# A change to a kernel

A Trainium2 kernel in raw Bass. Each change is traced through the code before it is run; then its result is given, and at the end why.

## The inputs

From the reference program:

~~~python
kernel_name = 'mk_gnn_ffn_d2_gnn_r8_078fe2'
~~~

The reference program's inputs, by name, type and shape:

~~~text
x: float32 [6250, 256]
src: int32 [106250]
dst: int32 [106250]
edge_weight: float32 [106250]
edge_weight1: float32 [106250, 1]
L0_gnn_W: float32 [256, 512]
L0_gnn_b: float32 [256]
L0_ffn_Wg: float32 [256, 8]
L0_ffn_bg: float32 [8]
L0_ffn_bias: float32 [8]
L0_ffn_W1: float32 [8, 256, 512]
L0_ffn_b1: float32 [8, 512]
L0_ffn_W2: float32 [8, 512, 256]
L0_ffn_b2: float32 [8, 256]
L1_gnn_Wp: float32 [128, 256]
L1_gnn_bp: float32 [128]
L1_gnn_W1: float32 [256, 128]
L1_gnn_b1: float32 [256]
L1_gnn_W2: float32 [256, 128]
L1_gnn_b2: float32 [256]
L1_ffn_router_w: float32 [8, 256]
L1_ffn_w1: float32 [8, 256, 256]
L1_ffn_b1: float32 [8, 256]
L1_ffn_w2: float32 [8, 256, 256]
L1_ffn_b2: float32 [8, 256]
~~~

## The kernel

This version passes the check below. Parts that the changes do not touch are left out, as marked.

~~~python
import numpy as np
import concourse.bass as bass
from concourse import mybir
from contextlib import ExitStack
F32 = mybir.dt.float32
BF16 = mybir.dt.bfloat16
F16 = mybir.dt.float16
I32 = mybir.dt.int32
ALU = mybir.AluOpType
ACT = mybir.ActivationFunctionType
AX = mybir.AxisListType.X
RMAX = bass.bass_isa.ReduceOp.max
P = 128
D = 256
KD = D // P
NX = 8
SUB = 4
T = SUB * P
GE = SUB * P
W = 40
SMALL = 13
LAG = 2
# ... lines 23 to 29 stand in the diff
TINY = 2.0 ** -40
# ... lines 31 to 38 left out
        first, last = ENDS[layer]
# ... lines 40 to 43 left out
        self.NT = len(self.B)
        self.T = [b * P for b in self.B]
# ... lines 46 to 48 left out
        self.NG = -(-e // GE)
        self.END = [min(self.NG, -(-((s + w) * e) // (n * GE)) + LAG) for s, w in zip(self.S, self.T)]
        self.END[-1] = self.NG
        self.NB = [-(-b // 2) for b in self.B]
        self.CB = [sum(self.NB[:t]) for t in range(self.NT + 1)]
        self.NF = -(-self.NPAD // T)
    def stage(self, g):
        return next(t for t in range(self.NT) if g < self.END[t])
    def groups(self, t):
        return range(self.END[t - 1] if t else 0, self.END[t])
def build_program(nc, a, n_nodes, n_edges):
    shapes = [Shape(n_nodes, n_edges, i) for i in range(2)]
    sh = shapes[0]
    NG, NPAD, NF = sh.NG, sh.NPAD, sh.NF
# ... lines 63 to 66 left out
    x2_d = nc.dram_tensor("x2_d", (NPAD, D), F32, kind="Internal").ap()
# ... lines 68 to 70 left out
    def rows(l, dram, t):
        return dram[l.ST[t]:l.ST[t] + l.TT[t], :].rearrange("(s p) d -> p s d", p=P)
    ctx = ExitStack()
    def sb(name, shape, dt=F32):
        return ctx.enter_context(nc.sbuf_tensor(name, shape, dt))
    def sem(name):
        return ctx.enter_context(nc.semaphore(name))
    def rep(x, axis, n):
        x = x.unsqueeze(axis)
        return x.broadcast_to([n if k == axis else d for k, d in enumerate(x.shape)])
    def wait(eng, s, value):
        if value > 0:
            eng.wait_ge(s, value)
# ... lines 84 to 88 left out
        def link(self, ins):
            self.n += 1
            ins.then_inc(self.sem, 1)
            self.eng.wait_ge(self.sem, self.n)
    with ctx:
        ident = sb("ident", [P, P])
        ident_b = sb("ident_b", [P, P], BF16)
        ident_h = sb("ident_h", [P, P], F16)
        ones_h = sb("ones_h", [P, P], F16)
# ... lines 98 to 100 left out
        spread = sb("spread", [3 * NX, NX, P], BF16)
        partmask = sb("partmask", [CP * NX, 3])
# ... lines 103 to 123 left out
        b2s = [sb(f"b2s{i}", [CP * NX, D], BF16) for i in range(2)]
# ... lines 125 to 134 left out
        RING = [4, 8]
        ring = sb("ring", [P, RING[0] * SUB * D])
# ... lines 137 to 144 left out
        oh0 = ohv[:, 0:4 * SUB * W].rearrange("p (r k n) -> p r k n", r=4, k=SUB)
        ohw0 = ohv[:, 4 * SUB * W:12 * SUB * W].rearrange("p (r k c n) -> p r k c n", r=4, k=SUB, c=2)
        ohw1 = ohbuf[:, :].rearrange("p (r k n) -> p r k n", r=8, k=SUB)
# ... lines 148 to 151 left out
        aggs = sb("aggs", [P, KD, T])
# ... lines 153 to 165 stand in the diff
        t0st = sb("t0st", [P, XR, 6])
# ... lines 167 to 170 left out
        stats = [sb(f"stats{i}", [P, SUB, 6]) for i in range(2)]
# ... lines 172 to 178 left out
        m4 = sb("m4", [P, 4, SUB])
# ... lines 180 to 208 stand in the diff
        s_ext = sem("extremes_ready")
# ... lines 210 to 222 left out
        class Layer:
            def __init__(self, i):
                def s(name):
                    return sem(f"l{i}_{name}")
# ... lines 227 to 242 left out
                self.xnT_ready = s("xnT_ready")
# ... lines 244 to 256 stand in the diff
                self.w2_loaded = s("w2_loaded")
# ... lines 258 to 260 left out
                self.scales_ready = s("scales_ready")
# ... lines 262 to 269 stand in the diff
                self.fb_gathered = [s(f"fb_gathered{k}") for k in range(-(-NF // 4))]
# ... lines 271 to 291 left out
                self.table, self.seed_d = (table0, table1)[i], (seed0_d, seed1_d)[i]
# ... lines 293 to 307 stand in the diff
                steps = [[] for _ in range(self.M * self.NT + 2)]
                self.begun = [[] for _ in range(4)]
                for t in range(1, self.NT):
                    turns = self.place(t)
                    gs = list(self.groups(t))
# ... lines 313 to 328 left out
            def at(self, t, n):
                k = self.M * t + n
                return self.steps[k] if k >= 0 else []
            def raw(self, k, n=1):
# ... lines 333 to 344 stand in the diff
        s_hraw, s_hT = sem("hT_summed"), sem("hT_ready")
        s_hps, s_hp = sem("hp_summed"), sem("hp_ready")
        s_hTw, s_hpw = sem("hT_stored"), sem("hp_stored")
        block = ctx.enter_context(nc.Block())
        def flat(x):
            return x.rearrange("p s d -> p (s d)")
# ... lines 351 to 355 left out
        def _(sp):
# ... lines 357 to 367 left out
                sp.dma_start(t0v[:, i * XR:(i + 1) * XR, :], stg[i % 2]).then_inc(s_t0w[i % 2], 16)
# ... lines 369 to 375 stand in the diff
                t0_load(i)
# ... lines 377 to 401 left out
            def general_store(l):
                with sp.If(flag):
                    with sp.Fori(0, NF) as u:
                        sp.wait_ge(l.fb_tile, u + 1)
                        sp.dma_start(l.seed_d[:, :, bass.ds(u * T, T)],
                            acc[:, 0:l.parts, 0:T]).then_inc(l.fb_stored, 16)
            def seed_load(l, u):
                o, n = l.ST[u], l.TT[u]
                with sp.If(flag):
                    sp.wait_ge(l.seed_wanted, u + 1)
                    sp.dma_start(acc[:, 0:l.parts, 0:n], l.seed_d[:, :, o:o + n]).then_inc(l.seed_loaded, 16)
            def inputs(l, u):
                if l.i == 0:
                    wait(sp, l.featT_summed, 2 * u)
                    sp.dma_start(feat[:, 0:l.BT[u], :], rows(l, table0, u)).then_inc(l.feat_loaded, 16)
                    src = a["x"]
                else:
                    wait(sp, l.lin_summed, l.CB[u])
                    sp.dma_start(hTl[:, 0:l.TT[u]], hT_d[:, l.ST[u]:l.ST[u] + l.TT[u]]).then_inc(l.feat_loaded, 16)
                    src = x2_d
# ... lines 422 to 439 stand in the diff
            general_store(L[0])
            for l, results in ((L[0], results0), (L[1], results1)):
                if l.i == 1:
                    b2_load(l)
                    general_store(l)
                    sp.wait_ge(L[0].out_stored, 16 * L[0].NT)
                    sp.wait_ge(s_hTw, 16 * L[0].NT)
# ... lines 447 to 517 left out
        def _(pe):
# ... lines 519 to 521 left out
            mm = pe.matmul
            def general_sums(l):
                with pe.If(flag):
                    for u in range(NF):
                        with pe.Fori(0, ET) as j:
# ... lines 527 to 529 left out
                            if l.i == 0:
                                for h in range(KD):
                                    for m, (x, y) in enumerate(PARTS):
# ... lines 533 to 542 stand in the diff
            def sum_first(l, gs):
# ... lines 544 to 573 stand in the diff
                e, c, x = n // l.HC, n % l.HC, xnT[t % 2]
                wait(pe, l.hid_active, l.M * t + n - 1)
                for k in range(KD):
                    for m, (i, j) in enumerate(PARTS):
# ... lines 578 to 617 stand in the diff
                                        ident[:, :])
                last.then_inc(then, 1)
# ... lines 620 to 661 left out
            def normed_transposed(l, u):
                pe.wait_ge(l.xn_ready, u + 1)
                for k in range(KD):
                    to_features(l, xn, u, k, k, l.xnT_summed)
            def logits(l, u):
                pe.wait_ge(l.xnT_ready, 2 * u + 2)
                for s in range(l.BT[u]):
                    for k in range(KD):
                        for m, (i, j) in enumerate(PARTS):
                            last = mm(psM[0][:, s * NX:(s + 1) * NX],
# ... lines 672 to 682 stand in the diff
                    sum_first(l, [g])
# ... lines 684 to 686 left out
                for _ in linear(l, 0):
                    pass
# ... lines 689 to 702 stand in the diff
                    for n in range(l.M):
                        if n + 2 < l.M:
# ... lines 705 to 717 stand in the diff
                                to_features(l, xn2, t - 1, 0, 0, s_x2Ts)
                                to_features(l, xn2, t - 1, 1, 1, s_x2Ts)
# ... lines 720 to 731 left out
                        if n == l.at_lin + 1:
                            next(products, None)
                        if n == l.at_norm:
# ... lines 735 to 744 stand in the diff
                    to_features(l, xn2, l.NT - 1, 1, 1, s_x2Ts)
# ... lines 746 to 748 left out
        def _(dve):
            link = Chain(dve, s_dve).link
            tt_, ts_ = dve.tensor_tensor, dve.tensor_scalar
# ... lines 752 to 836 left out
            def scales(l):
# ... lines 838 to 851 left out
                link(ts_(l.wgh[:, 0, :, :], l.wg[:, :, :], l.s_wg, None, ALU.mult))
                dve.scalar_tensor_tensor(l.wgh[:, 1, :, :], l.wg[:, :, :], l.s_wg, l.wgh[:, 0, :, :],
# ... lines 854 to 860 stand in the diff
                    link(tt_(b2f, b2f, b2p[k], ALU.subtract))
                link(ts_(b2p[0], b2p[0], partmask[:, 0:1], None, ALU.mult))
# ... lines 863 to 866 left out
                dve.sem_inc(l.scales_ready, 1)
            def matrix_low(l, k):
                dve.wait_ge(l.w_hi, k + 1)
                dve.scalar_tensor_tensor(l.part(k, 1), l.raw(k), l.s_w1 if k < NX else l.s_w2,
                                         l.part(k, 0), ALU.mult, ALU.subtract).then_inc(l.w_lo, 1)
            flag = dve.value_load(flag_i[0:1, 0:1], min_val=0, max_val=1)
            def general_windows(l):
                per = l.parts_made * ET + 2
                d2 = flat(dst_f[:, :, :])
                with dve.If(flag):
                    dve.memset(fb_off[:, :], 0.0).then_inc(l.fb_chain, 1)
                    dve.sem_inc(l.fb_used, 1)
                    with dve.Fori(0, NF) as u:
                        dve.wait_ge(l.fb_chain, u * per + 1)
                        dve.memset(acc[:, 0:l.parts, 0:T], 0.0).then_inc(l.fb_chain, 1)
                        with dve.Fori(0, ET) as j:
# ... lines 883 to 889 left out
                            if l.i == 0:
                                w2 = wpair[:, bass.ds(j, 1), :].rearrange("p o c -> p (o c)")
# ... lines 892 to 897 left out
                            else:
                                ts_(hid[0][:, :], iota[:, :], fb_d[:, 0:1], w1_s[:, bass.ds(j, 1)],
# ... lines 900 to 906 stand in the diff
                            hold(dve)
                        dve.wait_ge(l.fb_chain, u * per + l.parts_made * ET + 2)
                        ts_(fb_off[:, :], fb_off[:, :], float(T), None, ALU.add).then_inc(l.fb_chain, 1)
                        dve.sem_inc(l.fb_tile, 1)
# ... lines 911 to 914 left out
            def onehots(l, gs):
                for g in gs:
                    q = g % l.OB
                    wait(dve, l.group_summed, g - l.OB + 1)
                    d = rep(drel[:, g, :], 2, W)
                    i = rep(iota[:, 0:W], 1, SUB)
                    if l.i == 0:
                        link(tt_(oh0[:, q, :, :], i, d, ALU.is_equal))
                        tt_(ohw0[:, q, :, :, :], rep(oh0[:, q, :, :], 2, 2),
                            rep(wpair[:, g * SUB:(g + 1) * SUB, :], 3, W), ALU.mult)\
                            .then_inc(l.onehot_ready, 1)
                    else:
                        link(tt_(ohw1[:, q, :, :], i, d, ALU.is_equal))
                        tt_(ohw1[:, q, :, :], ohw1[:, q, :, :],
                            rep(w1_s[:, g * SUB:(g + 1) * SUB], 2, W), ALU.mult).then_inc(l.onehot_ready, 1)
            regs = {}
            def window_columns(l, g):
                n = min(4, NG - g)
                _, vals = nc.values_load_multi_w_load_instructions(
# ... lines 934 to 937 left out
            def add_windows(l, gs):
# ... lines 939 to 949 stand in the diff
                dve.wait_ge(l.window_added, l.END[u])
                hold(dve)
                with dve.If(flag):
                    dve.sem_inc(l.seed_wanted, 1)
                    dve.wait_ge(l.seed_loaded, 16 * u + 16)
                    hold(dve)
                wait(dve, l.lin_summed, l.CB[u])
                if l.i == 0:
                    deg = acc[:, 2, 0:n]
                    link(ts_(deg, deg, 1.0, wscl[:, 1:2], ALU.max, ALU.mult))
                    for k in range(l.BT[u]):
                        part = deg[:, k * P:(k + 1) * P]
# ... lines 962 to 976 left out
            def biased(l, u):
                dve.wait_ge(l.xin_loaded, 16 * u + 16)
# ... lines 979 to 985 stand in the diff
                last.then_inc(then, 1)
            def ln_apply(out, x, i, b, then):
                link(dve.reciprocal(rs[i][:, 0:b], sd[i][:, 0:b]))
                for s in range(b):
                    last = ts_(out[:, s, :], x[:, s, :], mv[i][:, s, 0:1], rs[i][:, s:s + 1],
# ... lines 991 to 999 stand in the diff
                    p = psM[b][:, 0:(v.stop - v.start) * D].rearrange("p (s d) -> p s d", d=D)
                    link(tt_(r[:, v, :], p, xin[:, v, :], ALU.add))
                    for s in range(v.start, v.stop):
                        last = dve.bn_stats(stats[0][:, s, :], r[:, s, :])
                    link(last)
# ... lines 1005 to 1022 stand in the diff
                ps = psM[0][:, 0:b * NX].rearrange("p (s e) -> p s e", s=b)
# ... lines 1024 to 1030 left out
                tt_(lgd[:, 0:b, :], g, rep(m4[:, 0, 0:b], 2, NX), ALU.subtract).then_inc(l.logits_taken, 1)
            def gate_weights(l, u):
                dve.wait_ge(l.exp_done, u + 1)
                b = l.BT[u]
                e, p = ex[:, 0:b, :], pr[:, 0:b, :]
                sums, inv = m4[:, 1, 0:b], m4[:, 2, 0:b]
                if l.i == 0:
                    key = lg[:, 0:b, :]
                else:
                    key = p
                    link(dve.reduce_sum(sums, e, AX))
                    link(dve.reciprocal(inv, sums))
                    link(tt_(p, e, rep(inv, 2, NX), ALU.mult))
                other = rep(key, 2, NX)
                own = rep(key, 3, NX)
                gtb, eqb = gt[:, 0:b, :, :], eq[:, 0:b, :, :]
                tt_(gtb, other, own, ALU.is_gt)
                link(tt_(eqb, other, own, ALU.is_equal))
                low = rep(lower[:, :], 1, b)
# ... lines 1050 to 1056 stand in the diff
                if l.i == 0:
                    yield
                link(tt_(cb, mb, (e if l.i == 0 else p), ALU.mult))
                link(dve.reduce_sum(sums, cb, AX))
# ... lines 1061 to 1076 stand in the diff
                    dve.wait_ge(l.xnT_copied, 2 * u + k + 1)
# ... lines 1078 to 1111 stand in the diff
                    onehots(l, [g])
# ... lines 1113 to 1125 left out
                def begin(k):
                    if k < 4:
                        onehots(l, l.begun[k])
                    if k:
                        add_windows(l, l.begun[k - 1])
# ... lines 1131 to 1138 left out
                normed_low(l, 0)
# ... lines 1140 to 1167 stand in the diff
                            taking = take(l, t + 1)
                        if n >= l.at_take:
# ... lines 1170 to 1172 left out
                        if n == l.at_lin + 1:
                            adding = residual(l, t + 1)
# ... lines 1175 to 1183 left out
                        if n == l.at_gate + 2:
                            weighing = gate_weights(l, t + 1)
# ... lines 1186 to 1192 left out
        def _(act):
# ... lines 1194 to 1217 left out
            def take_root(l, u):
                act.wait_ge(l.agg_ready, u + 1)
                f(aggs[:, 1, 0:l.TT[u]], aggs[:, 0, 0:l.TT[u]], ACT.Sqrt).then_inc(l.agg_root, 1)
            def feat_copied(l, u):
                wait(act, l.lin_summed, l.CB[u])
                wait(act, s_hraw, u - 1)
# ... lines 1224 to 1227 left out
            def deviation(l, u):
                act.wait_ge(l.ln_stats, u + 1)
                root(0, l.BT[u], l.ln_sd)
            def normed_copied(l, u):
                for k in range(KD):
                    act.wait_ge(l.xnT_summed, 2 * u + k + 1)
                    f(xnT[u % 2][:, 0, k, 0:l.TT[u]], psM[k][:, 0:l.TT[u]], ACT.Copy, scale=XS)\
                        .then_inc(l.xnT_copied, 1)
# ... lines 1236 to 1264 stand in the diff
            def result_copied(tt):
                act.wait_ge(L[0].lin_summed, L[0].CB[min(tt + 2, L[0].NT)])
                for k in range(KD):
                    act.wait_ge(s_x2Ts, 2 * tt + k + 1)
                    f(x2T[:, k, 0:L[0].TT[tt]], psM[k][:, 0:L[0].TT[tt]], ACT.Copy).then_inc(s_x2T, 1)
            def projected(tt):
                act.wait_ge(s_hraw, tt + 1)
                wait(act, s_hTw, 16 * tt)
                wait(act, s_hps, tt)
                f(hT[:, 0:L[0].TT[tt]], psM[0][:, 0:L[0].TT[tt]], ACT.Relu, bias=bp[:, :]).then_inc(s_hT, 1)
            def squared(tt):
                act.wait_ge(s_hps, tt + 1)
                wait(act, s_hpw, 16 * tt)
                f(flat(hp[:, 0:L[0].BT[tt], :]), psM[1][:, 0:L[0].TT[tt]], ACT.Square).then_inc(s_hp, 1)
            act.wait_ge(s_wl, 16 * SMALL)
            for l in L:
# ... lines 1281 to 1292 left out
                normed_copied(l, 0)
# ... lines 1294 to 1300 stand in the diff
                    for n in range(l.M):
                        if n + 1 < l.M:
                            active(l, t, n + 1)
# ... lines 1304 to 1311 stand in the diff
                            if n == 7:
# ... lines 1313 to 1325 left out
                        if n == l.at_norm + 1:
# ... lines 1327 to 1335 stand in the diff
                    projected(l.NT - 1)
                    squared(l.NT - 1)
def laid_out(inputs, n_nodes, n_edges):
    shapes = [Shape(n_nodes, n_edges, i) for i in range(2)]
    sh = shapes[0]
    NG = sh.NG
# ... lines 1342 to 1351 left out
    def columns(b):
# ... lines 1353 to 1359 stand in the diff
        partmask[j, :, j] = 1
# ... lines 1361 to 1363 left out
    return {
# ... lines 1365 to 1378 left out
        "ident": np.eye(P, dtype=f32),
# ... lines 1380 to 1386 stand in the diff
    import concourse.bacc as bacc
    from concourse.bass_utils import run_bass_kernel_spmd
    n_nodes, n_edges = inputs["x"].shape[0], inputs["src"].shape[0]
# ... lines 1390 to 1397 left out
~~~

## The check

Each version is built for the chip and then run in the instruction-level simulator with its race detector on. The run must end, and the outputs must be finite and agree with the reference within bounds. A version can fail by a data race, a semaphore race, a deadlock, NaN or inf, wrong values, a read of memory that it has not written, or a refusal by the build. The simulator fills memory that was never written with NaN and refuses most reads of bytes that still belong to an earlier tile. The race detector takes semaphore waits and drains, with what follows from them, as order. Queue order serves between TensorE's matmuls and transposes, except in the row-tile case below; on another engine it does not order a compute instruction's write after an earlier compute instruction's read, whatever the distance. It also counts as data races, when nothing orders them, two engines on one PSUM bank and 32-partition quadrant, reads included; two matmuls from different row tiles of one tiling mode into one bank and quadrant; and two Pool instructions in which different Q7 cores both read or both write the same 16 partitions, the cores being counted from each operand's start partition. A wait on an engine's compute instruction covers its earlier compute instructions. Most reads of SBUF or PSUM bytes last written under another tensor's name are refused, padding included.

## Change 1, to the kernel above

~~~diff
--- before.py
+++ after.py
@@ -23,7 +23,7 @@
 ENDS = (([], [2, 2, 1]), ([], [2, 2, 1]))
 WACC = T + 256
 HC0, HC1 = 4, 2
-CP = 9
+CP = 3
 EPS = 1e-5
 PARTS = ((0, 0), (0, 1), (1, 0))
 XS = 2.0 ** 11
@@ -153,13 +153,12 @@
         xin = sb("xin", [P, SUB, D])
         feat = sb("feat", [P, SUB, 2 * D], F16)
         featT = sb("featT", [P, KD, T])
-        res = [sb(f"res{i}", [P, SUB, D]) for i in range(2)]
+        res = [sb(f"res{i}", [P, SUB, D]) for i in range(3)]
         xn = sb("xn", [P, SUB, D])
         xnT = [sb(f"xnT{i}", [P, 2, KD, T], F16) for i in range(2)]
         hid = [sb(f"hid{i}", [P, T]) for i in range(4)]
         hsc = [sb(f"hsc{i}", [P, 2, T], F16) for i in range(2)]
-        yT = sb("yT", [P, KD, T])
-        x2 = sb("x2", [P, SUB, D])
+        scr = sb("scr", [P, 2 * T])
         x2T = featT
         hT = sb("hT", [P, T])
         hp = sb("hp", [P, SUB, P])
@@ -180,29 +179,24 @@
         gt = sb("gt", [P, SUB, NX, NX])
         eq = sb("eq", [P, SUB, NX, NX])
         mask = sb("mask", [P, SUB, NX])
-        comb = sb("comb", [P, SUB, NX])
-        crem = sb("crem", [P, SUB, NX])
-        c72 = sb("c72", [P, SUB, CP * NX], BF16)
+        comb = [sb(f"comb{i}", [P, SUB, NX]) for i in range(2)]
         xn2 = xn
         hTl = featT[:, 0, :]
-        spread_f = x2[0:3 * NX, :, :].rearrange("p s d -> p (s d)")
+        spread_f = xn[0:3 * NX, :, :].rearrange("p s d -> p (s d)")
         ext = hT[:, 0:2 * NG + 1]
-        extr = yT[:, :, :].rearrange("p k n -> p (k n)")[:, 0:2 * NG + 1]
+        extr = scr[:, 0:2 * NG + 1]
         chk = aggs[:, :, :].rearrange("p k n -> p (k n)")[:, 0:4 * NG].rearrange("p (a g) -> p a g", a=4)
         wide = hT[:, 0:NG]
         b2f = featT[0:CP * NX, 1, 0:D]
-        b2p = [yT[:, :, :].rearrange("p k n -> p (k n)")[0:CP * NX, k * D:(k + 1) * D] for k in range(3)]
+        b2p = [scr[0:CP * NX, k * D:(k + 1) * D] for k in range(3)]
         fb_oh = sb("fb_oh", [P, T], F16)
         fb_ow = hsc[0]
         fb_d = sb("fb_d", [P, 1])
         fb_off = sb("fb_off", [P, 1])
-        cT = [sb(f"cT{i}", [CP * NX, T], BF16) for i in range(2)]
         psH = [ctx.enter_context(nc.psum_tensor(f"psH{i}", [P, 512], F32)) for i in range(2)]
         psY = [ctx.enter_context(nc.psum_tensor(f"psY{i}", [P, 512], F32)) for i in range(2)]
-        psC = ctx.enter_context(nc.psum_tensor("psC", [P, 512], F32))
-        psE = ctx.enter_context(nc.psum_tensor("psE", [P, 512], F32))
+        psE = [ctx.enter_context(nc.psum_tensor(f"psE{i}", [P, 512], F32)) for i in range(2)]
         psM = [ctx.enter_context(nc.psum_tensor(f"psM{i}", [P, 512], F32)) for i in range(2)]
-        cps = psM[1][:, :].bitcast(BF16).rearrange("p (s n) -> p s n", s=2 * SUB)
         s_const = sem("const_loaded")
         s_edge = sem("edges_loaded")
         s_wl = sem("weights_loaded")
@@ -244,13 +238,8 @@
                 self.logits_summed = s("logits_summed")
                 self.logits_taken = s("logits_taken")
                 self.exp_done = s("exp_done")
-                self.comb_split = s("comb_split")
-                self.combT_summed = s("combT_summed")
-                self.comb_ready = s("comb_ready")
-                self.spread_ready = s("spread_ready")
                 self.hid_summed = s("hid_summed")
                 self.hid_active = s("hid_active")
-                self.hid_scaled = s("hid_scaled")
                 self.hid_hi = s("hid_hi")
                 self.hid_lo = s("hid_lo")
                 self.w1_loaded = s("w1_loaded")
@@ -262,8 +251,7 @@
                 self.w_hi = s("w_hi")
                 self.w_lo = s("w_lo")
                 self.hid_used = s("hid_used")
-                self.y_copied = s("y_copied")
-                self.ytok_summed = s("ytok_summed")
+                self.y_added = s("y_added")
                 self.out_ready = s("out_ready")
                 self.out_stored = s("out_stored")
                 self.fb_idx = s("fb_idx")
@@ -293,15 +281,15 @@
                 self.parts = (3, 1)[i]
                 self.parts_made = (2, 1)[i]
                 self.OB = (4, 8)[i]
-                self.at_take, self.at_lin, self.at_norm, self.at_gate, self.at_comb = (
-                    (13, 18, 22, 24, 29), (1, 3, 7, 9, 13))[i]
+                self.at_take, self.at_lin, self.at_norm, self.at_gate = (
+                    (13, 18, 22, 24), (4, 6, 10, 12))[i]
                 self.at_feat = 13
                 self.at_bias = (12, 2)[i]
                 self.at_mags = ((3, 4, 6, 7), (2, 3, 4, 5))[i]
                 self.at_scales = (10, 8)[i]
                 self.at_reduce = 10
                 self.at_split = (16, 16, 16)
-                self.turn = (18, 1)[i]
+                self.turn = (18, 5)[i]
                 self.early = (0.5, 0.0)[i]
                 self.plan()
             def plan(self):
@@ -333,12 +321,19 @@
                 return wbuf[:, (k + 1) * self.slot:(k + 1 + n) * self.slot]
             def part(self, k, j):
                 return wbuf_h[:, (2 * k + j) * self.slot:(2 * k + j + 1) * self.slot]
+            def window(self, g):
+                o = g % self.OB // 2 * self.parts * W
+                return psE[g % 2][:, o:o + self.parts * W]
             def w1(self, e, j, k, c):
                 o = (k * self.HC + c) * P
                 return self.part(e, j)[:, o:o + P]
-            def w2(self, e, j, c, d):
-                o = c * D + d * P
-                return self.part(NX + e, j)[:, o:o + P]
+            def w2(self, e, j, c):
+                o = c * D
+                return self.part(NX + e, j)[:, o:o + D]
+            def y(self, s):
+                return psY[s // 2][:, s % 2 * D:(s % 2 + 1) * D]
+            def added(self, t, e, b):
+                return NX * self.CB[t] + e * self.NB[t] + b + 1
         L = [Layer(0), Layer(1)]
         s_ln2m, s_ln2s, s_x2n = sem("ln2_stats"), sem("ln2_sd"), sem("x2n_ready")
         s_x2Ts, s_x2T = sem("x2T_summed"), sem("x2T_copied")
@@ -369,7 +364,7 @@
             t0_load(0)
             t0_load(1)
             for dst, s in ((ident, "ident"), (iota, "iota"), (lower, "lower"),
-                           (partmask, "partmask"), (x2, "spread")):
+                           (partmask, "partmask"), (xn, "spread")):
                 dst = spread_f if s == "spread" else dst[:, :]
                 sp.dma_start(dst, a[s]).then_inc(s_const, 16)
             for i in range(2, NX7):
@@ -422,18 +417,18 @@
                 wait(sp, l.res_ready, u)
                 sp.dma_start(xin[:, 0:l.BT[u], :], rows(l, src, u)).then_inc(l.xin_loaded, 16)
             def results0(tt):
-                sp.wait_ge(L[0].out_ready, L[0].CB[tt + 1])
-                sp.dma_start(rows(L[0], x2_d, tt), x2[:, 0:L[0].BT[tt], :]).then_inc(L[0].out_stored, 16)
+                sp.wait_ge(L[0].out_ready, tt + 1)
+                sp.dma_start(rows(L[0], x2_d, tt), res[tt % 3][:, 0:L[0].BT[tt], :]).then_inc(L[0].out_stored, 16)
                 sp.wait_ge(s_hT, tt + 1)
                 sp.dma_start(hT_d[:, L[0].ST[tt]:L[0].ST[tt] + L[0].TT[tt]], hT[:, 0:L[0].TT[tt]]).then_inc(s_hTw, 16)
                 sp.wait_ge(s_hp, tt + 1)
                 sp.dma_start(rows(L[0], table1, tt), hp[:, 0:L[0].BT[tt], :]).then_inc(s_hpw, 16)
             def results1(tt):
-                sp.wait_ge(L[1].out_ready, L[1].CB[tt + 1])
+                sp.wait_ge(L[1].out_ready, tt + 1)
                 if tt < L[1].NT - 1:
-                    sp.dma_start(rows(L[1], a["out"], tt), x2[:, 0:L[1].BT[tt], :]).then_inc(L[1].out_stored, 16)
+                    sp.dma_start(rows(L[1], a["out"], tt), res[tt % 3][:, 0:L[1].BT[tt], :]).then_inc(L[1].out_stored, 16)
                 else:
-                    sp.dma_start(a["out"][L[1].ST[tt]:n_nodes, :], x2[0:n_nodes - L[1].ST[tt], 0, :])\
+                    sp.dma_start(a["out"][L[1].ST[tt]:n_nodes, :], res[tt % 3][0:n_nodes - L[1].ST[tt], 0, :])\
                       .then_inc(L[1].out_stored, 16)
             for q in range(2):
                 sp.wait_ge(s_t0w[q], 16 * ((NX7 + 1 - q) // 2))
@@ -533,10 +528,10 @@
                                         o = x * D + h * P
                                         mm(psH[h][:, 0:T], l.ring[:, 0, 0, o:o + P], fb_ow[:, y, :],
                                            start=(m == 0), stop=(m == 2))
-                                mm(psC[:, 0:T], ones_h[:, :], fb_oh[:, :], start=True, stop=True)\
+                                mm(psE[0][:, 0:T], ones_h[:, :], fb_oh[:, :], start=True, stop=True)\
                                     .then_inc(l.fb_summed, 1)
                             else:
-                                mm(psC[:, 0:T], l.ring[:, 0, 0, :], hid[0][:, :], start=True, stop=True)\
+                                mm(psE[0][:, 0:T], l.ring[:, 0, 0, :], hid[0][:, :], start=True, stop=True)\
                                     .then_inc(l.fb_summed, 1)
             def settle():
                 mm(psY[0][:, 0:1], ones_h[:, :], ones_h[:, 0:1], start=True, stop=True)
@@ -544,30 +539,34 @@
                 if gs:
                     pe.wait_ge(l.onehot_ready, gs[-1] + 1)
                     settle()
-                    if gs[0]:
-                        pe.wait_ge(l.window_added, gs[0])
+                    if gs[0] > 1:
+                        pe.wait_ge(l.window_added, gs[0] - 1)
                         settle()
                 sum_groups(l, gs)
             def sum_groups(l, gs):
-                assert len(gs) <= 4
-                for g in gs:
-                    pe.wait_ge(l.gathered[g % l.R], 16 * SUB * (g // l.R + 1))
-                    r, q = g % l.R, g % l.OB
-                    o = q * l.parts * W
+                for i, g in enumerate(gs):
+                    r, q, ps = g % l.R, g % l.OB, l.window(g)
+                    following = gs[i + 1] if i + 1 < len(gs) else 0
                     if l.i == 0:
+                        pe.wait_ge(l.onehot_ready, g + 1)
+                        for k in range(SUB):
+                            mm(ps[:, 2 * W:3 * W], ones_h[:, :], oh0[:, q, k, :], start=(k == 0), stop=(k == SUB - 1))
+                        pe.wait_ge(l.gathered[r], 16 * SUB * (g // l.R + 1))
                         for h in range(KD):
                             for k in range(SUB):
                                 for m, (x, y) in enumerate(PARTS):
+                                    if h == 1 and k == 0 and m == 0 and following > 1:
+                                        pe.wait_ge(l.window_added, following - 1)
                                     c = x * D + h * P
-                                    mm(psE[:, o + h * W:o + (h + 1) * W], l.ring[:, r, k, c:c + P],
-                                       ohw0[:, q, k, y, :], start=(k == 0 and m == 0),
-                                       stop=(k == SUB - 1 and m == 2))
+                                    last = mm(ps[:, h * W:(h + 1) * W], l.ring[:, r, k, c:c + P],
+                                              ohw0[:, q, k, y, :], start=(k == 0 and m == 0),
+                                              stop=(k == SUB - 1 and m == 2))
+                    else:
+                        pe.wait_ge(l.gathered[r], 16 * SUB * (g // l.R + 1))
                         for k in range(SUB):
-                            last = mm(psE[:, o + 2 * W:o + 3 * W], ones_h[:, :], oh0[:, q, k, :],
-                                      start=(k == 0), stop=(k == SUB - 1))
-                    else:
-                        for k in range(SUB):
-                            last = mm(psE[:, o:o + W], l.ring[:, r, k, :], ohw1[:, q, k, :],
+                            if k == 2 and following > 1:
+                                pe.wait_ge(l.window_added, following - 1)
+                            last = mm(ps, l.ring[:, r, k, :], ohw1[:, q, k, :],
                                       start=(k == 0), stop=(k == SUB - 1))
                     last.then_inc(l.group_summed, 1)
             def up(l, t, n):
@@ -578,40 +577,33 @@
                         last = mm(psH[n % 2][:, 0:l.TT[t]], l.w1(e, i, k, c), x[:, j, k, 0:l.TT[t]],
                                   start=(k == 0 and m == 0), stop=(k == KD - 1 and m == 2))
                 last.then_inc(l.hid_summed, 1)
-            def spread_weights(l, t, e):
-                wait(pe, l.hid_scaled, l.M * t + l.HC * e)
-                mm(psC[:, 0:l.TT[t]], spread[:, e, :], cT[t % 2][0:3 * NX, 0:l.TT[t]], start=True, stop=True)\
-                    .then_inc(l.spread_ready, 1)
             def down(l, t, n):
-                e, c = n // l.HC, n % l.HC
-                if n == 0:
-                    wait(pe, l.y_copied, t)
-                    for d in range(KD):
-                        mm(psY[d][:, 0:l.TT[t]], b2s[l.i][:, d * P:(d + 1) * P], cT[t % 2][:, 0:l.TT[t]],
-                           start=True, stop=False)
-                gs = l.at(t, n)
-                pe.wait_ge(l.hid_lo, l.M * t + n + 1)
-                for d in range(KD):
-                    for m, (i, j) in enumerate(PARTS):
-                        if d == 0 and m == 1 and n + 2 == l.M and t < l.NT - 1:
-                            pe.wait_ge(l.comb_ready, t + 2)
-                        if d == 0 and m == 1 and n == l.at_lin and l.i == 1 and 0 < t < l.NT - 1:
-                            pe.wait_ge(l.out_ready, l.CB[t])
-                        if d == 1 and m == 0 and gs:
-                            pe.wait_ge(l.onehot_ready, gs[-1] + 1)
-                        if d == 1 and m == 2 and gs:
-                            pe.wait_ge(l.window_added, gs[0])
-                        last = mm(psY[d][:, 0:l.TT[t]], l.w2(e, i, c, d), hsc[n % 2][:, j, 0:l.TT[t]],
-                                  start=False, stop=(n == l.M - 1 and m == 2))
+                e, c, b = n // l.HC, n % l.HC, l.BT[t]
+                x, gs = hsc[n % 2], l.at(t, n)
+                if c == 0:
+                    for s in range(b):
+                        if s % 2 == 0 and (e or t):
+                            pe.wait_ge(l.y_added, l.added(t, e - 1, s // 2) if e else NX * l.CB[t])
+                        mm(l.y(s), spread[:, e, :], b2s[l.i][:, :], start=(s % 2 == 0), stop=False)
+                for s in range(b):
+                    v = slice(s * P, (s + 1) * P)
+                    for j in range(2):
+                        if s == 0 and j == 0:
+                            pe.wait_ge(l.hid_hi, l.M * t + n + 1)
+                        if s == 0 and j == 1 and l.i == 1 and n == l.at_lin and t < l.NT - 1:
+                            pe.wait_ge(l.logits_taken, t + 1)
+                        if s == b - 1 and j == 1 and gs and gs[0] > 1:
+                            pe.wait_ge(l.window_added, gs[0] - 1)
+                        mm(l.y(s), x[:, 0, v], l.w2(e, j, c), start=False, stop=False)
+                for s in range(b):
+                    v = slice(s * P, (s + 1) * P)
+                    if s == 0:
+                        pe.wait_ge(l.hid_lo, l.M * t + n + 1)
+                    if s == b - 1 and gs and l.i == 1:
+                        pe.wait_ge(l.onehot_ready, gs[-1] + 1)
+                    last = mm(l.y(s), x[:, 1, v], l.w2(e, 0, c), start=False,
+                              stop=(c == l.HC - 1 and (s % 2 == 1 or s == b - 1)))
                 last.then_inc(l.hid_used, 1)
-            def back_to_tokens(l, tt):
-                pe.wait_ge(l.y_copied, tt + 1)
-                for b in range(l.NB[tt]):
-                    for s in range(2 * b, min(2 * b + 2, l.BT[tt])):
-                        for k in range(KD):
-                            o = (s % 2) * D + k * P
-                            last = pe.transpose(psM[b][:, o:o + P], yT[:, k, s * P:(s + 1) * P], ident[:, :])
-                    last.then_inc(l.ytok_summed, 1)
             def to_features(l, src, t, b, k, then):
                 for s in range(l.BT[t]):
                     last = pe.transpose(psM[b][:, s * P:(s + 1) * P], src[:, s, k * P:(k + 1) * P],
@@ -672,11 +664,6 @@
                                       xnT[u % 2][:, j, k, s * P:(s + 1) * P], l.wgh[:, i, k, :],
                                       start=(k == 0 and m == 0), stop=(k == KD - 1 and m == 2))
                 last.then_inc(l.logits_summed, 1)
-            def weights_transposed(l, u):
-                pe.wait_ge(l.comb_split, u + 1)
-                for s in range(l.BT[u]):
-                    last = pe.transpose(cps[0:CP * NX, s, :], c72[:, s, :], ident_b[:, :])
-                last.then_inc(l.combT_summed, 1)
             for l in L:
                 general_sums(l)
                 for g in l.groups(0):
@@ -689,14 +676,11 @@
                 sum_first(l, l.begun[0])
                 normed_transposed(l, 0)
                 sum_first(l, l.begun[1])
+                sum_first(l, l.begun[2])
                 logits(l, 0)
-                sum_first(l, l.begun[2])
-                weights_transposed(l, 0)
                 sum_first(l, l.begun[3])
                 pe.wait_ge(l.w_lo, 2 * NX)
-                pe.wait_ge(l.comb_ready, 1)
                 up(l, 0, 0)
-                spread_weights(l, 0, 0)
                 up(l, 0, 1)
                 for t in range(l.NT):
                     last = t == l.NT - 1
@@ -705,13 +689,7 @@
                             up(l, t, n + 2)
                         elif not last:
                             up(l, t + 1, n + 2 - l.M)
-                        if n + 2 < l.M and (n + 2) % l.HC == 0:
-                            spread_weights(l, t, (n + 2) // l.HC)
                         down(l, t, n)
-                        if n + 2 == l.M and not last:
-                            spread_weights(l, t + 1, 0)
-                        if n == 1 and t:
-                            back_to_tokens(l, t - 1)
                         if l.i == 0 and t:
                             if n == 6:
                                 pe.wait_ge(s_x2n, t)
@@ -735,10 +713,6 @@
                             normed_transposed(l, t + 1)
                         if n == l.at_gate:
                             logits(l, t + 1)
-                        if n == l.at_comb:
-                            weights_transposed(l, t + 1)
-                pe.wait_ge(s_hp, l.NT - 1) if l.i == 0 else pe.wait_ge(l.out_ready, l.CB[l.NT - 1])
-                back_to_tokens(l, l.NT - 1)
                 if l.i == 0:
                     pe.wait_ge(s_x2n, l.NT)
                     to_features(l, xn2, l.NT - 1, 0, 0, s_x2Ts)
@@ -854,7 +828,7 @@
                                          ALU.mult, ALU.subtract)
                 dve.wait_ge(l.b2_loaded, 16 * CP)
                 bb, n = b2s[l.i][:, :], CP * NX
-                link(ts_(b2f, b2f, l.s_w2[0:n, :], None, ALU.mult))
+                link(ts_(b2f, b2f, l.s_w2[0:n, :], l.s_h[0:n, :], ALU.mult, ALU.mult))
                 for k in range(3):
                     link(dve.tensor_copy(bb, b2f))
                     link(dve.tensor_copy(b2p[k], bb))
@@ -900,7 +874,7 @@
                                     ALU.is_equal, ALU.mult).then_inc(l.fb_onehot, 1)
                             dve.wait_ge(l.fb_summed, n + 1)
                             for k in range(l.parts):
-                                ps = (psH[0], psH[1], psC)[k] if l.i == 0 else psC
+                                ps = (psH[0], psH[1], psE[0])[k] if l.i == 0 else psE[0]
                                 last = tt_(acc[:, k, 0:T], acc[:, k, 0:T], ps[:, 0:T], ALU.add)
                             last.then_inc(l.fb_used, 1)
                             dve.wait_ge(l.fb_used, n + 2)
@@ -939,11 +913,10 @@
                 for g in gs:
                     if g % 4 == 0:
                         window_columns(l, g)
-                    dve.wait_ge(l.group_summed, gs[-1] + 1)
+                    dve.wait_ge(l.group_summed, g + 1)
                     wait(dve, l.window_added, g)
                     v = acc[:, 0:l.parts, bass.ds(regs[g], W)]
-                    o = (g % l.OB) * l.parts * W
-                    ps = psE[:, o:o + l.parts * W].rearrange("p (k n) -> p k n", k=l.parts)
+                    ps = l.window(g).rearrange("p (k n) -> p k n", k=l.parts)
                     tt_(v, v, ps, ALU.add).then_inc(l.window_added, 1)
             def take(l, u):
                 n = l.TT[u]
@@ -979,7 +952,7 @@
                 b = l.BT[u]
                 bias = rep((gnn0_b[:, :] if l.i == 0 else gnn1_b[:, 0, :]), 1, b)
                 link(tt_(xin[:, 0:b, :], xin[:, 0:b, :], bias, ALU.add))
-            def joined(x, i, b, then):
+            def joined(i, b, then):
                 hold(dve)
                 for s in range(b):
                     last = dve.bn_aggr(mv[i][:, s, :], stats[i][:, s, :])
@@ -991,9 +964,8 @@
                                ALU.subtract, ALU.mult)
                 last.then_inc(then, 1)
             def residual(l, u):
-                if u:
-                    wait(dve, l.out_ready, l.CB[u - 1])
-                r = res[u % 2]
+                wait(dve, l.out_stored, 16 * (u - 2))
+                r = res[u % 3]
                 for b in range(l.NB[u]):
                     dve.wait_ge(l.lin_summed, l.CB[u] + b + 1)
                     v = slice(2 * b, min(2 * b + 2, l.BT[u]))
@@ -1005,18 +977,18 @@
                     if b < l.NB[u] - 1:
                         yield
                 dve.sem_inc(l.res_ready, 1)
-                joined(r, 0, l.BT[u], l.ln_stats)
+                joined(0, l.BT[u], l.ln_stats)
             def normed(l, u):
                 dve.wait_ge(l.ln_sd, u + 1)
                 wait(dve, l.xnT_summed, 2 * u)
                 if l.i == 0:
                     wait(dve, s_x2Ts, 2 * u - 2)
                 b = l.BT[u]
-                ln_apply(xn, res[u % 2], 0, b, l.xn_ready)
+                ln_apply(xn, res[u % 3], 0, b, l.xn_ready)
                 if l.i == 1:
                     dve.wait_ge(l.xn_ready, u + 1)
-                    link(tt_(flat(res[u % 2][:, 0:b, :]), flat(res[u % 2][:, 0:b, :]), flat(xn[:, 0:b, :]),
-                             ALU.add))
+                    r = flat(res[u % 3][:, 0:b, :])
+                    link(tt_(r, r, flat(xn[:, 0:b, :]), ALU.add))
             def gate_max(l, u):
                 dve.wait_ge(l.logits_summed, u + 1)
                 b = l.BT[u]
@@ -1050,7 +1022,7 @@
                 e3 = eqb.rearrange("p s e j -> p s (e j)")
                 link(tt_(e3, e3, low, ALU.mult))
                 yield
-                mb, cb, rb = mask[:, 0:b, :], comb[:, 0:b, :], crem[:, 0:b, :]
+                mb, cb = mask[:, 0:b, :], comb[u % 2][:, 0:b, :]
                 link(tt_(gtb, gtb, eqb, ALU.add))
                 link(dve.reduce_sum(mb, gtb, AX))
                 link(ts_(mb, mb, 1.5, None, ALU.is_lt))
@@ -1061,16 +1033,8 @@
                 if l.i == 1:
                     link(ts_(sums, sums, 1e-12, None, ALU.max))
                 link(dve.reciprocal(inv, sums))
-                link(ts_(inv, inv, l.s_h, None, ALU.mult))
-                link(tt_(rb, cb, rep(inv, 2, NX), ALU.mult))
-                yield
-                wait(dve, l.combT_summed, u)
-                for k in range(3):
-                    c4 = c72[:, 0:b, :].rearrange("p s (j i e) -> p s j i e", j=3, i=3)
-                    link(dve.tensor_copy(c4[:, :, :, k, :], rep(rb, 2, 3)))
-                    if k < 2:
-                        link(tt_(rb, rb, c4[:, :, 0, k, :], ALU.subtract))
-                dve.sem_inc(l.comb_split, 1)
+                link(ts_(inv, inv, l.un_y, None, ALU.mult))
+                link(tt_(cb, cb, rep(inv, 2, NX), ALU.mult))
             def normed_low(l, u):
                 n = l.TT[u]
                 for k in range(KD):
@@ -1078,34 +1042,33 @@
                     dve.scalar_tensor_tensor(xnT[u % 2][:, 1, k, 0:n], psM[k][:, 0:n], XS,
                                              xnT[u % 2][:, 0, k, 0:n],
                                              ALU.mult, ALU.subtract).then_inc(l.xnT_ready, 1)
-            def scale(l, t, n):
-                dve.wait_ge(l.hid_active, l.M * t + n + 1)
-                if n % l.HC == 0:
-                    dve.wait_ge(l.spread_ready, NX * t + n // l.HC + 1)
-                h = hid[n % 4][:, 0:l.TT[t]]
-                tt_(h, h, psC[:, 0:l.TT[t]], ALU.mult).then_inc(l.hid_scaled, 1)
             def hidden_low(l, t, n):
                 dve.wait_ge(l.hid_hi, l.M * t + n + 1)
-                tt_(hsc[n % 2][:, 1, 0:l.TT[t]], hid[n % 4][:, 0:l.TT[t]], hsc[n % 2][:, 0, 0:l.TT[t]],
-                    ALU.subtract).then_inc(l.hid_lo, 1)
+                v = slice(0, l.TT[t])
+                dve.scalar_tensor_tensor(hsc[n % 2][:, 1, v], hid[n % 4][:, v], l.s_h, hsc[n % 2][:, 0, v],
+                                         ALU.mult, ALU.subtract).then_inc(l.hid_lo, 1)
+            def weighted(l, t, e):
+                dve.wait_ge(l.hid_used, l.M * t + (e + 1) * l.HC)
+                for b in range(l.NB[t]):
+                    if e:
+                        dve.wait_ge(l.y_added, l.added(t, e - 1, b))
+                    for s in range(2 * b, min(2 * b + 2, l.BT[t])):
+                        r = res[t % 3][:, s, :]
+                        last = dve.scalar_tensor_tensor(r, l.y(s), comb[t % 2][:, s, e:e + 1], r, ALU.mult, ALU.add)
+                    last.then_inc(l.y_added, 1)
             def result(l, tt):
-                wait(dve, l.out_stored, 16 * tt)
-                for b in range(l.NB[tt]):
-                    dve.wait_ge(l.ytok_summed, l.CB[tt] + b + 1)
-                    v = slice(2 * b, min(2 * b + 2, l.BT[tt]))
-                    tt_(x2[:, v, :], res[tt % 2][:, v, :],
-                        psM[b][:, 0:(v.stop - v.start) * D].rearrange("p (s d) -> p s d", d=D), ALU.add)\
-                        .then_inc(l.out_ready, 1)
-                if l.i == 0:
-                    dve.wait_ge(l.out_ready, l.CB[tt + 1])
+                weighted(l, tt, NX - 1)
+                dve.wait_ge(l.y_added, NX * l.CB[tt + 1])
+                dve.sem_inc(l.out_ready, 1)
+                if l.i == 0:
                     for s in range(l.BT[tt]):
-                        last = dve.bn_stats(stats[1][:, s, :], x2[:, s, :])
+                        last = dve.bn_stats(stats[1][:, s, :], res[tt % 3][:, s, :])
                     link(last)
-                    joined(x2, 1, l.BT[tt], s_ln2m)
+                    joined(1, l.BT[tt], s_ln2m)
             def result_normed(tt):
                 dve.wait_ge(s_ln2s, tt + 1)
                 dve.wait_ge(L[0].xnT_summed, 2 * min(tt + 2, L[0].NT))
-                ln_apply(xn2, x2, 1, L[0].BT[tt], s_x2n)
+                ln_apply(xn2, res[tt % 3], 1, L[0].BT[tt], s_x2n)
             for l in L:
                 general_windows(l)
                 for g in l.groups(0):
@@ -1140,28 +1103,29 @@
                 for k in range(l.at_split[2], 2 * NX):
                     matrix_low(l, k)
                 begin(2)
+                begin(3)
                 gate_max(l, 0)
-                begin(3)
-                for _ in gate_weights(l, 0):
-                    pass
                 begin(4)
                 onehots(l, l.at(0, 0))
-                scale(l, 0, 0)
+                weighing = gate_weights(l, 0)
                 for t in range(l.NT):
                     last = t == l.NT - 1
-                    taking = adding = weighing = None
+                    taking = adding = None
                     for n in range(l.M):
-                        if n + 1 < l.M:
-                            scale(l, t, n + 1)
-                        elif not last:
-                            scale(l, t + 1, 0)
                         hidden_low(l, t, n)
+                        if n == l.HC:
+                            for _ in weighing:
+                                pass
+                        if n and n % l.HC == 0:
+                            weighted(l, t, n // l.HC - 1)
+                        if n == 0 and t:
+                            result(l, t - 1)
                         add_windows(l, l.at(t, n - 1))
                         onehots(l, l.at(t, n + 1))
-                        if n == 2 and t:
-                            result(l, t - 1)
-                        if n == 4 and t and l.i == 0:
+                        if n == 3 and t and l.i == 0:
                             result_normed(t - 1)
+                        if n < l.HC:
+                            next(weighing, None)
                         if last:
                             continue
                         if n == l.at_take:
@@ -1236,29 +1200,20 @@
             def exponent(l, u):
                 act.wait_ge(l.logits_taken, u + 1)
                 f(ex[:, 0:l.BT[u], :], lgd[:, 0:l.BT[u], :], ACT.Exp).then_inc(l.exp_done, 1)
-            def weights_copied(l, u):
-                act.wait_ge(l.combT_summed, u + 1)
-                f(cT[u % 2][:, 0:l.TT[u]].rearrange("k (s p) -> k s p", p=P), cps[0:CP * NX, 0:l.BT[u], :], ACT.Copy)\
-                    .then_inc(l.comb_ready, 1)
             def active(l, t, n):
                 act.wait_ge(l.hid_summed, l.M * t + n + 1)
                 wait(act, l.hid_lo, l.M * t + n - 3)
                 f(hid[n % 4][:, 0:l.TT[t]], psH[n % 2][:, 0:l.TT[t]], (ACT.Relu, ACT.Gelu)[l.i], scale=l.un_up,
                   bias=l.b1[:, n // l.HC, n % l.HC:n % l.HC + 1]).then_inc(l.hid_active, 1)
             def hidden_high(l, t, n):
-                act.wait_ge(l.hid_scaled, l.M * t + n + 1)
+                act.wait_ge(l.hid_active, l.M * t + n + 1)
                 wait(act, l.hid_used, l.M * t + n - 1)
-                f(hsc[n % 2][:, 0, 0:l.TT[t]], hid[n % 4][:, 0:l.TT[t]], ACT.Copy).then_inc(l.hid_hi, 1)
+                f(hsc[n % 2][:, 0, 0:l.TT[t]], hid[n % 4][:, 0:l.TT[t]], ACT.Copy, scale=l.s_h)\
+                    .then_inc(l.hid_hi, 1)
             def matrix_high(l, k):
                 wait(act, l.w_lo, k)
                 f(l.part(k, 0), l.raw(k), ACT.Copy, scale=l.s_w1 if k < NX else l.s_w2)\
                     .then_inc(l.w_hi, 1)
-            def sum_copied(l, tt):
-                act.wait_ge(l.hid_used, l.M * tt + l.M)
-                wait(act, l.ytok_summed, l.CB[tt])
-                for k in range(KD):
-                    last = f(yT[:, k, 0:l.TT[tt]], psY[k][:, 0:l.TT[tt]], ACT.Copy, scale=l.un_y)
-                last.then_inc(l.y_copied, 1)
             def result_deviation(tt):
                 act.wait_ge(s_ln2m, tt + 1)
                 root(1, L[0].BT[tt], s_ln2s)
@@ -1294,7 +1249,6 @@
                 for k in range(l.at_split[2], 2 * NX):
                     matrix_high(l, k)
                 exponent(l, 0)
-                weights_copied(l, 0)
                 active(l, 0, 0)
                 for t in range(l.NT):
                     last = t == l.NT - 1
@@ -1304,8 +1258,6 @@
                         elif not last:
                             active(l, t + 1, 0)
                         hidden_high(l, t, n)
-                        if n == 0 and t:
-                            sum_copied(l, t - 1)
                         if l.i == 0 and t:
                             if n == 4:
                                 result_deviation(t - 1)
@@ -1327,9 +1279,6 @@
                             normed_copied(l, t + 1)
                         if n == l.at_gate + 1:
                             exponent(l, t + 1)
-                        if n == l.at_comb + 1:
-                            weights_copied(l, t + 1)
-                sum_copied(l, l.NT - 1)
                 if l.i == 0:
                     result_deviation(l.NT - 1)
                     result_copied(l.NT - 1)
@@ -1353,7 +1302,7 @@
         return np.ascontiguousarray(b.reshape(NX, -1, P).transpose(2, 0, 1))
     f32 = np.float32
     spread = np.zeros((3, NX, NX, P), f32)
-    partmask = np.zeros((3, 3 * NX, 3), f32)
+    partmask = np.zeros((3, NX, 3), f32)
     for e in range(NX):
         spread[:, e, e, :] = 1
     for j in range(3):
@@ -1380,7 +1329,7 @@
         "iota": np.tile(np.arange(T, dtype=f32), (P, 1)),
         "lower": np.tile(np.tril(np.ones((NX, NX), f32), -1).reshape(1, -1), (P, 1)),
         "spread": spread.reshape(3 * NX, NX * P),
-        "partmask": partmask.reshape(9 * NX, 3),
+        "partmask": partmask.reshape(3 * NX, 3),
         "floor": np.tile(floor, (P, 1, 1, 1)),
     }
 def kernel(**inputs):
~~~

### Trace

1. The hunks in order.
   - `CP` goes 9→3.
   - `res` has three buffers. `yT`, `x2`, `crem`, `c72`, `cT` go; `scr` comes; `comb` is doubled. `spread_f` moves to `xn`, `extr` and `b2p` to `scr`.
   - `psC` goes and `psE` gets two banks.
   - The comb, spread, scaled, y_copied and ytok semaphores go; `y_added` comes. `at_*` and `turn` change for layer 1.
   - `window`, `w2`, `y` and `added` are defined.
   - SP stores `res[tt % 3]` on `out_ready` tt+1.
   - PE: the fallback sums use `psE[0]`, `sum_groups` alternates banks, `down` produces token-major sums per expert, and back_to_tokens and weights_transposed go.
   - DVE: `b2f` is scaled by `s_h`, `weighted` comes, and `result`, `residual` and the gate are reworked.
   - ACT: `hidden_high` applies `s_h`.
   - Host: `partmask` becomes 24 rows.

2. Space. PSUM is psH 2, psY 2, psE 2, psM 2, which makes 8 banks. SBUF adds 4 KiB (`res`) and 4 KiB (`scr`) and drops 8 KiB (`yT`, `x2`), `cT`, `c72` and `crem`, so it shrinks. `b2p` ends at column 768 of 1024. `xn[0:24]` flattens to 1024 = NX·P, the size `spread` needs.

3. Bias arithmetic. `spread` row j·8+e is one for expert e, and `b2s` row j·8+e is split part j of b2[e] (`partmask[j, :, j] = 1`). K is 24 on both operands and both are bf16. The product is b2[e]·s_w2·s_h, matching `hid·s_h` times `w2·s_w2`. `un_y` enters through `comb`, one value per token. Scale closes, with `un_y` itself defined in lines left out.

4. Do two accumulations in one psY bank spoil each other? `start=(s % 2 == 0)` clears the bank's bits, then s odd finds them clear on columns 256..511 and overwrites, as the Trainium skill's PSUM page states for one first_mm per bank. All later matmuls have start False. Products are hi·hi, hi·lo (`w2(e, j, c)`, j 0 and 1) and lo·hi. `x[:, 0, v]` is [128,128], `w2` is [128,256] and the output is 256 columns. The K=24 matmul sits at row 0, so no second row tile of its mode writes the bank.

5. psY between PE and DVE. `weighted(e)` waits `hid_used` M·t+(e+1)·HC. PE at c=0 of expert e waits `added(t, e-1, s//2)` before s=0 and s=2. For t=0, NB=2, e=1 these are 1 and 2, exactly the increments after banks 0 and 1. For e=0, t>0 the wait is NX·CB[t], all of the previous tile. PE never writes a bank DVE still reads.

6. Does that make a cycle? At n=4 of layer 0, DVE runs `hidden_low(t,4)` and then `weighted(t,0)`, which needs down(t,3). down(t,3) needs `hid_lo` 3, already given. down(t,4) needs `hid_lo` 4 and `y_added`, both from this step. ACT's `hidden_high(t,4)` needs `hid_used` M·t+3, i.e. down(t,2). At n=0, `result(t-1)` needs down(t-1, M-1), issued earlier. No cycle.

7. `result_normed` moved to n=3, yet ACT's `result_deviation` runs at n=4. ACT first does active(t,5), which needs up(t,5), issued on PE before down(t,3), and `hid_lo` M·t+2. It then does `hidden_high(t,4)`, needing down(t,2). DVE has given `hid_lo` through 3, so ACT arrives.

8. `comb`. The generator for tile t is finished at `n == l.HC`, just before `weighted(t,0)`, and its last write is linked. `weighing` is no longer reset per tile, so it carries over. `comb[t%2]` is rewritten during t+1, after `result(t)` waits `y_added` NX·CB[t+1], which orders those reads.

9. `res`. Tile t+3 reuses tile t's buffer and waits `out_stored` 16·(t+1), the store of tile t. `result_normed(t)`'s read is covered by normed(t+2), which waits `s_x2Ts` 2t+2. `weighted(t,0)` writes `res` after `ln_apply` read it; in layer 0 the order runs xn_ready, transposes, ACT copies, `xnT_copied` in `normed_low`. For layer 1's first tiles, SP waits `L[0].out_stored` for all tiles before loading `xin` from `x2_d`, and residual follows `xin_loaded`. The successive `weighted` calls wait `y_added` of e-1.

10. Hidden rings. `hidden_high` waits `hid_active`; `hidden_low` waits `hid_hi`. active(n) waits `hid_lo` of n-4, which implies both readers. hsc slot n%2 waits down(n-2). PE waits `hid_hi` before reading half 0 and `hid_lo` before half 1.

11. psE. Group g uses bank g%2; layer 0 offsets are 0 and 120, 240 columns in all. Before group g PE waits `window_added` g-1, so groups up to g-2, the last in that bank, are read. Within a batch the wait is `following - 1`. With [g, g+1] it needs group g-1, added by DVE at step n. Batches of three followed by three in layer 0 could stall: group g+1 would wait for g to be added while `onehots` for g+5 waits for g+1 summed. Batch sizes come from `place`, left out, so no such batch is shown. Pairs pass: `onehots` of g+3 needs only g summed.

12. Start of layer. PE runs begun[1], begun[2], logits, begun[3]; DVE runs begin(2), begin(3), gate_max, begin(4). begin(3) adds begun[2], summed before logits, so the reordering agrees. `settle` writes psY[0], unopened there; for layer 1, PE has waited `s_x2n` NT, after layer 0's last DVE psY read. The fallback's psE[0] reads precede the one-hots that group 0 waits on.

13. Waits gone with removed blocks.
   - `comb_ready` covered `b2s`; PE now waits `w_lo` 2·NX, from DVE instructions that use the scales, after the split.
   - The `s_hp` wait before the tail is replaced by `s_x2n` ≥ NT, through `s_ln2s`, which follows ACT's earlier squared copies.
   - Layer 1's `out_ready` guard on psM becomes `logits_taken` t+1 before linear, and psM has no back-transposes left.
   - The copy out of `spread_f` stands in lines left out.

14. Operands. `scalar_tensor_tensor` in `weighted` has one PSUM tensor, one SBUF tensor and a [P,1] fp32 scalar; ACT's `scale=l.s_h` is a pointer like `un_up`. All are legal.

15. No fault follows from the printed lines. The riskiest new access is PE restarting a psY bank while DVE accumulates the previous expert; `pe.wait_ge(l.y_added, ...)` closes it. The remaining doubt is the unseen group placement and a possible slot stall. The forecast is that the version should pass.

Verdict before the run: it passes the check (chance of passing: 77 in 100).

### Result

The version passed the check. It also gave the right result on a Trainium2 chip.

## Why change 1 passed

A near version deadlocked:

~~~text
DeadlockException: Deadlock detected!
simulate(): machine quiescent with 51 timeline(s) still parked — deadlock:
  core 0 I-24547: parked on SemWait { wait: SyncWait { sync_type: semaphore, id: 178, ant_name: Some("l1_window_added"), wait_mode: sem_ge_imm, wait_value: Some(20), wait_reg: None }, receive_overhead_ns: 29 }
  core 0 I-38070: parked on SemWait { wait: SyncWait { sync_type: semaphore, id: 177, ant_name: Some("l1_group_summed"), wait_mode: sem_ge_imm, wait_value: Some(22), wait_reg: None }, receive_overhead_ns: 11 }
[cut]
~~~

From that version to this one:

~~~diff
--- before.py
+++ after.py
@@ -914,5 +914,5 @@
                     if g % 4 == 0:
                         window_columns(l, g)
-                    dve.wait_ge(l.group_summed, gs[-1] + 1)
+                    dve.wait_ge(l.group_summed, g + 1)
                     wait(dve, l.window_added, g)
                     v = acc[:, 0:l.parts, bass.ds(regs[g], W)]
~~~

The closest call is the new two-bank `psE` handshake. Inside a batch PE now waits on DVE before switching banks: `if k == 2 and following > 1:` then `pe.wait_ge(l.window_added, following - 1)`. So DVE must be able to add a group before its batch is complete. The change provides that with `dve.wait_ge(l.group_summed, g + 1)`.

The near version kept `gs[-1] + 1`. Its message shows `l1_group_summed` awaited at 22, so DVE's batch ends at group 21. `l1_window_added` is awaited at 20, which fits PE inside group 20 with `following` 21, needing group 19 added. The message does not name the lines, but the batch likely holds at least groups 19, 20 and 21. DVE would not add 19 until 21 was summed, and PE could not finish 20 until 19 was added: a cycle.

With `g + 1`, DVE adds 19 once `group_summed` reaches 20, which PE signals before entering group 20. The old code could wait for the whole batch because its groups had separate slices of one `psE` and `sum_groups` held no `window_added` wait. The deciding rule, that each wait needs an increment not itself behind that wait, comes from the code and the message.

The trace in hindsight. Step 11 came nearest, tracing "Within a batch the wait is `following - 1`", but it never tied DVE's wait to `g + 1`, the line that decides the case. It rested on pairs, with `place` left out; the near run points to a likely layer 1 batch of three or more. One count is wrong there: "`onehots` of g+3 needs only g summed" in the group sense used for g+5. With `OB` 4 the wait value is g, so groups through g-1. Its layer 0 stall for consecutive triples is consistent with the code; the pass shows it did not arise at the checked shape, and other placements are not run. Step 13 leans partly on left-out lines for the ACT order.

To carry over. When a batch of PSUM sums gains a mid-batch wait on its consumer, check that the consumer waits per group and not for the batch's end; try a batch of three over two banks.
